# A change to a kernel

A Trainium2 kernel in raw Bass. Each change is traced through the code before it is run; then its result is given, and at the end why.

## The inputs

The reference program's inputs, by name, type and shape:

~~~text
x: float32 [32, 128, 128]
ctx_1024: float32 [32, 128, 128]
mask_BxS2_fk1: float32 [32, 128]
L0_xattn_Wq: float32 [128, 128]
L0_xattn_bq: float32 [128]
L0_xattn_Wk: float32 [128, 128]
L0_xattn_bk: float32 [128]
L0_xattn_Wv: float32 [128, 128]
L0_xattn_bv: float32 [128]
L0_xattn_Wo: float32 [128, 128]
L0_xattn_bo: float32 [128]
L0_ffn_gate_w: float32 [32, 128]
L0_ffn_w1: float32 [32, 128, 96]
L0_ffn_w3: float32 [32, 128, 96]
L0_ffn_w2: float32 [32, 96, 128]
L0_ffn_e_bias: float32 [32]
L1_xattn_Wq: float32 [128, 1024]
L1_xattn_Wk: float32 [128, 1024]
L1_xattn_Wv: float32 [128, 1024]
L1_xattn_Wo: float32 [1024, 128]
L1_ffn_gate_w: float32 [128, 8]
L1_ffn_w1: float32 [8, 128, 64]
L1_ffn_w3: float32 [8, 128, 64]
L1_ffn_w2: float32 [8, 64, 128]
L1_ffn_ws1: float32 [128, 128]
L1_ffn_ws3: float32 [128, 128]
L1_ffn_ws2: float32 [128, 128]
~~~

## The kernel

This version passes the check below. Parts that the changes do not touch are left out, as marked.

~~~python
import concourse.bass as bass
from concourse import mybir
from contextlib import ExitStack
import math
import numpy as np
F32 = mybir.dt.float32
F32R = mybir.dt.float32r
F16 = mybir.dt.float16
I32 = mybir.dt.int32
U32 = mybir.dt.uint32
ACT = mybir.ActivationFunctionType
ALU = mybir.AluOpType
AX = mybir.AxisListType
B, S, D = 32, 128, 128
# ... lines 15 to 17 left out
GB = 4
G = B // GB
EPS = 1e-5
E0, I0, K0 = 32, 96, 4
E1, I1, K1, HS = 8, 64, 2, 128
TINY = 1e-37
LIFT = 64.0
LN_LIFT = math.log(LIFT)
# ... lines 26 to 43 stand in the diff
    lifted = LN_LIFT / scale
    def sb(name, shape, dt=F32):
        return mem.enter_context(nc.sbuf_tensor(f"{name}_a0", shape, dt))
    def sem(name):
        return mem.enter_context(nc.semaphore(f"{name}_a0"))
    ident = const["ident"]
    xhat = sb("xhat", [P, GB, D])
    stats, meanvar = sb("stats", [P, GB, 6]), sb("meanvar", [P, GB, 2])
    vareps, rstd = sb("vareps", [P, GB]), sb("rstd", [P, GB])
    x_hi, x_lo = sb("x_hi", [P, 512], F32R), sb("x_lo", [P, 512], F32R)
    c_hi, c_lo = sb("c_hi", [P, 512], F32R), sb("c_lo", [P, 512], F32R)
    q_hl, k_hl = sb("q_hl", [P, 2, 512], F16), sb("k_hl", [P, 2, 512], F16)
    q_pad, k_x = sb("q_pad", [P, NB0, 4, 4, 512], F16), sb("k_x", [P, NB0, 4, 512], F16)
    nothing, unit = sb("nothing", [1, 1536], F16), sb("unit", [1, 512], F16)
    v_hi, v_lo = sb("v_hi", [P, NB0, GB, H, D0 + 1], F16), sb("v_lo", [P, NB0, GB, H, D0 + 1], F16)
    negmax, negmax_t = sb("negmax", [P, 2, H]), sb("negmax_t", [H, 4, P], F16)
    probs = sb("probs", [P, NPR, 1024])
    p_hi, p_lo = sb("p_hi", [P, RING0, 1024], F16), sb("p_lo", [P, RING0, 1024], F16)
    rden, att, att_t = sb("rden", [P, H]), sb("att", [P, D]), sb("att_t", [P, D])
    narrow_q, narrow_k = dram
    T_BANK, M_BANK, PV, F_BANK = psum[:, 0:4, :], psum[:, 4:6, :], psum[:, 6, :], psum[:, 7, :]
# ... lines 65 to 71 stand in the diff
    s_sc, s_exp_hi, s_plo, s_pv = sem("scores"), sem("exp_hi"), sem("p_lo"), sem("pv")
    s_rden, s_att, s_att_mm, s_att_t, s_out, s_x = (sem(n) for n in ("rden", "att", "att_mm", "att_t", "out", "x"))
# ... lines 74 to 110 stand in the diff
            for s in range(FIRST, LAST):
# ... lines 112 to 125 stand in the diff
                b, j = divmod(s, 2)
                tok = slice(b % GB * P, (b % GB + 1) * P)
                par = b // GB % NB0
                pe.wait_ge(s_row[b % 4], 16 * (b // 4 + 1))
                if s >= 2:
                    pe.wait_ge(s_exp_hi, s - 1)
                for r in (2 * j, 2 * j + 1):
                    last_ = nc.tensor.matmul(T_BANK[:, 2 * (s % 2) + r % 2, :], k_x[:, par, r, tok], q_pad[:, par, r, :, tok],
                                             start=True, stop=True)
                last_.then_inc(s_sc, 1)
            def maxima(s):
                b, j = divmod(s, 2)
                tok = slice(b % GB * P, (b % GB + 1) * P)
                par = b // GB % NB0
# ... lines 140 to 146 stand in the diff
                    for i in range(4):
                        last_ = nc.tensor.matmul(M_BANK[:, r % 2, i * P:(i + 1) * P], q_pad[:, par, r, i, tok],
                                                 k_x[:, par, r, tok], start=True, stop=True)
                last_.then_inc(s_mm, 1)
            def transpose_maxima(b, s):
                pe.wait_ge(s_max, 2 * b + 2)
                if b:
                    pe.wait_ge(s_nmt, b)
                if n := fills_before(s):
                    pe.wait_ge(s_lo, n)
                nc.tensor.transpose(F_BANK[0:H, 0:P], negmax[:, b % 2, :], ident[:]).then_inc(s_nmt_mm, 1)
            def values(s):
# ... lines 159 to 165 stand in the diff
                for r in (2 * j, 2 * j + 1):
                    for i in range(4):
                        h = 4 * r + i
                        o = PV[:, h * (D0 + 1):(h + 1) * (D0 + 1)]
                        q = slice((4 * (r % 2) + i) * P, (4 * (r % 2) + i + 1) * P)
                        hi, lo = v_hi[:, par, b % GB, h, :], v_lo[:, par, b % GB, h, :]
                        nc.tensor.matmul(o, p_hi[:, s % RING0, q], hi, start=True, stop=False)
                        nc.tensor.matmul(o, p_hi[:, s % RING0, q], lo, start=False, stop=False)
                        last_ = nc.tensor.matmul(o, p_lo[:, s % RING0, q], hi, start=False, stop=True)
                last_.then_inc(s_pv, 1)
            def transpose_att(b):
                pe.wait_ge(s_att, b + 1)
                nc.tensor.transpose(ATT_T, att[:, :], ident[:]).then_inc(s_att_mm, 1)
            def project(b):
                pe.wait_ge(s_att_t, b + 1)
# ... lines 181 to 204 stand in the diff
                else:
                    w_hi, w_lo = w["wv"]
                    for t in range(GB):
                        o, tok = F_BANK[:, t * D:(t + 1) * D], slice(t * P, (t + 1) * P)
                        nc.tensor.matmul(o, c_hi[:, tok], w_hi[:, :], start=True, stop=False)
                        nc.tensor.matmul(o, c_hi[:, tok], w_lo[:, :], start=False, stop=False)
                        last_ = nc.tensor.matmul(o, c_lo[:, tok], w_hi[:, :], start=False, stop=True)
                last_.then_inc(s_fill, 1)
            for s in range(FIRST, LAST):
                even = s % 2 == 0
                if 0 <= s < NP:
                    scores(s)
                if even and 0 <= s - 3 < NP:
                    values(s - 3)
                if even and 0 <= s + LM0 - 2 < NP:
                    transpose_maxima((s + LM0 - 2) // 2, s)
                if 0 <= s + LM0 < NP:
                    maxima(s + LM0)
                if not even and 0 <= s - 5 < NP:
                    project((s - 5) // 2)
                if fill_of(s):
                    fill(s)
                if not even and 0 <= s - 3 < NP:
                    values(s - 3)
                if even and 0 <= s - 4 < NP:
                    transpose_att((s - 4) // 2)
# ... lines 231 to 243 stand in the diff
                        act.wait_ge(s_spill_k, 16 * g)
                    nc.scalar.activation((q_hl, k_hl)[m][:, 0, :], F_BANK, ACT.Identity,
                                         bias=w["bias"][:, m:m + 1]).then_inc(s_hi, 1)
                else:
                    if g >= NB0:
                        act.wait_ge(s_pv, 8 * (g - NB0) + 8)
                    nc.scalar.activation(v_hi[:, g % NB0, :, :, 0:D0].rearrange("p j h d -> p (j h) d"),
                                         F_BANK.rearrange("p (h d) -> p h d", d=D0), ACT.Copy).then_inc(s_hi, 1)
            act.wait_ge(s_set, 1)
            for s in range(FIRST, LAST):
                even = s % 2 == 0
                if not even and 0 <= s - 5 < NP:
# ... lines 256 to 259 left out
                    nc.scalar.activation(att_t[:, :], ATT_T, ACT.Copy).then_inc(s_att_t, 1)
                if 0 <= s < NP:
                    act.wait_ge(s_sc, s + 1)
# ... lines 263 to 269 left out
                if fill_of(s):
                    fill(s)
        @block.vector
        def _(dve):
            def statistics(g, t):
                if g == 1 and t == 0:
                    dve.wait_ge(const["s_rest"], 32)
                if g and t == 0:
                    dve.wait_ge(s_mv, g)
                last_ = nc.vector.bn_stats(stats[:, t, :], x_all[:, (g * GB + t) * D:(g * GB + t + 1) * D])
                if t == GB - 1:
                    last_.then_inc(s_stats, 1)
            def aggregate(g):
                dve.wait_ge(s_stats, g + 1)
                if g:
                    dve.wait_ge(s_xhat, g)
                for t in range(GB):
# ... lines 287 to 300 stand in the diff
                else:
                    last_ = nc.vector.tensor_tensor(
                        v_lo[:, g % NB0, :, :, 0:D0].rearrange("p j h d -> p (j h) d"),
                        F_BANK.rearrange("p (h d) -> p h d", d=D0),
                        v_hi[:, g % NB0, :, :, 0:D0].rearrange("p j h d -> p (j h) d"), ALU.subtract)
                last_.then_inc(s_lo, 1)
            def maxima(s):
# ... lines 308 to 311 left out
                nc.vector.tensor_reduce(negmax[:, b % 2, 8 * j:8 * j + 8], M_BANK.rearrange("p r (i k) -> p (r i) k", k=P),
                                        AX.X, ALU.max, negate=True).then_inc(s_max, 1)
            def turned_maxima(b):
# ... lines 315 to 317 left out
                nc.vector.tensor_single_scalar(negmax_t[:, b % 4, :], F_BANK[0:H, 0:P], lifted, ALU.add).then_inc(s_nmt, 1)
            def normalise(b):
# ... lines 320 to 325 left out
                nc.vector.tensor_tensor(att[:, :].rearrange("p (h d) -> p h d", d=D0), o[:, :, 0:D0],
                                        rden[:, :].unsqueeze(2).broadcast_to([P, H, D0]),
                                        ALU.mult).then_inc(s_att, 1)
            def add(b):
                dve.wait_ge(s_out, b + 1)
                x_b = x_all[:, b * D:(b + 1) * D]
                nc.vector.tensor_tensor(x_b, OUT, x_b, ALU.add).then_inc(s_x, 1)
# ... lines 333 to 343 stand in the diff
                if even and 0 <= s - 4 < NP:
                    normalise((s - 4) // 2)
                if even and 0 <= s + LM0 - 2 < NP:
                    turned_maxima((s + LM0 - 2) // 2)
                if not even and 0 <= s - 5 < NP:
                    add((s - 5) // 2)
                if 0 <= s + LM0 < NP:
# ... lines 351 to 358 stand in the diff
                    aggregate(1)
                g, at = divmod(s + 27, 8)
                if 2 <= g < G and at < GB:
                    statistics(g, at)
                if 2 <= g < G and at == GB:
                    aggregate(g)
        @block.gpsimd
        def _(pool):
            def deviation(g):
                pool.wait_ge(s_mv, g + 1)
                nc.gpsimd.tensor_tensor(vareps[:, :], meanvar[:, :, 1], const["eps"][:, :].broadcast_to([P, GB]),
                                        ALU.add).then_inc(s_rstd, 1)
                pool.wait_ge(s_rstd, 2 * g + 1)
                nc.gpsimd.tensor_tensor(rstd[:, :], vareps[:, :], const["power"][:, :].broadcast_to([P, GB]),
                                        ALU.pow).then_inc(s_rstd, 1)
# ... lines 374 to 380 stand in the diff
                    last_.then_inc(s_xhat, 1)
            deviation(0)
            for n in range(GB):
                normal(0, n)
            for s in range(FIRST, LAST):
# ... lines 386 to 394 left out
                if 0 <= s < NP:
# ... lines 396 to 400 left out
LM1 = 4
def work1(s):
# ... lines 403 to 420 left out
    if s % 2 == 0 and 0 <= s - 4 < 2 * B:
        head.append(("out", (s - 4) // 2))
    if s % 2 == 0 and 0 <= s + 2 < 2 * B:
        tail.append(("nmt", (s + 2) // 2))
    if 0 <= s - 2 < 2 * B:
        tail.append(("att", s - 2))
    for kind, lag in (("y", 13), ("l", 14), ("m", 17)):
# ... lines 428 to 431 left out
    g, at = divmod(s + 21, 8)
# ... lines 433 to 442 left out
def attention1(nc, mem, psum, x_all, const, w, rows_y, chosen, kept, gate, y, comb_t):
    NP = 2 * B
# ... lines 445 to 448 left out
    def sb(name, shape, dt=F32):
        return mem.enter_context(nc.sbuf_tensor(f"{name}_a1", shape, dt))
    def sem(name):
        return mem.enter_context(nc.semaphore(f"{name}_a1"))
    ident, sel, mask = const["ident"], w["sel"], const["mask"]
    keys, vals = kept
    xhat = sb("xhat", [P, GB, D])
    stats, meanvar = sb("stats", [P, GB, 6]), sb("meanvar", [P, GB, 2])
    vareps, invdev, rstd = sb("vareps", [P, GB]), sb("invdev", [P, GB]), sb("rstd", [P, GB])
    x_hi, x_lo = sb("x_hi", [P, 512], F16), sb("x_lo", [P, 512], F16)
# ... lines 459 to 466 left out
    T_BANK, M_BANK, PV = psum[:, 0:2, :], psum[:, 2:4, :], psum[:, 4:6, 0:4 * (HD + 1)]
    SHARED = [psum[:, 6 + n, :] for n in range(RING1)]
    s_set, s_stats, s_mv, s_var, s_rstd, s_xhat = (sem(n) for n in ("set", "stats", "mv", "var", "rstd", "xhat"))
    s_keys, s_vals = [sem(f"keys{n}") for n in range(2)], [sem(f"vals{n}") for n in range(2)]
    s_full, s_upper, s_free = ([sem(f"{n}{i}") for i in range(RING1)] for n in ("full", "upper", "free"))
    s_mm, s_max, s_sc, s_exp, s_pv = (sem(n) for n in ("max_mm", "max", "scores", "exp", "pv"))
    s_den, s_rden, s_att = sem("den"), sem("rden"), sem("att")
    s_fetch, s_add, s_whole = [sem(f"fetch{n}") for n in range(NF1)], sem("add"), sem("whole")
# ... lines 475 to 480 left out
    s_stats2, s_mv2, s_rstd2, s_xhat2, s_choice, s_comb = (
        sem(n) for n in ("stats2", "mv2", "rstd2", "xhat2", "choice", "comb"))
    def lane(part, i):
        return slice(part * 512 + i * P, part * 512 + (i + 1) * P)
    with nc.Block() as block:
        @block.sync
        def _(sp):
            for g in range(G):
                if g >= 2:
                    sp.wait_ge(s_sc, 8 * (g - 2) + 8)
# ... lines 491 to 498 left out
        def _(pe):
# ... lines 500 to 502 left out
            def scores(s):
# ... lines 504 to 508 left out
                for i in range(4):
                    ch = 4 * j + i
                    for hi_q, hi_k in ((True, True), (False, True), (True, False)):
                        for part in range(2):
                            rows = slice(64 * part, 64 * part + 64)
# ... lines 514 to 516 left out
                    for part in range(2):
                        rows = slice(64 * part, 64 * part + 64)
                        last_ = nc.tensor.matmul(T_BANK[:, part, i * P:(i + 1) * P], sel[rows, ch, :],
                                                 negmax_t[rows, b % 2, :], start=False, stop=True)
                last_.then_inc(s_sc, 1)
            def maxima(s):
# ... lines 523 to 527 left out
                if s:
                    pe.wait_ge(s_max, s)
                for i in range(4):
                    for part in range(2):
                        rows = slice(64 * part, 64 * part + 64)
# ... lines 533 to 535 left out
            def values(s):
# ... lines 537 to 541 left out
                if s:
                    pe.wait_ge(s_att, s)
# ... lines 544 to 549 left out
            def shared(item):
# ... lines 551 to 559 left out
                elif kind == "q":
                    await_free(("x", (n[0], 0)))
                    w_hi, w_lo = w["wq"]
# ... lines 563 to 583 left out
                elif kind == "nmt":
                    pe.wait_ge(s_max, 2 * n + 2)
                    last_ = nc.tensor.transpose(o[:, 0:P], negmax[:, n % 2, :], ident[:])
                elif kind == "att":
                    b, j = divmod(n, 2)
                    pe.wait_ge(s_att, n + 1)
# ... lines 590 to 612 left out
        def _(act):
            def exponentials(s):
                act.wait_ge(s_sc, s + 1)
# ... lines 616 to 619 left out
            def shared(item):
# ... lines 621 to 626 left out
                if kind == "x":
                    nc.scalar.activation(x_hi[:, :], o, ACT.Copy).then_inc(s_upper[bank], 1)
                elif kind == "q":
                    if n[0] >= 2:
                        act.wait_ge(s_sc, 8 * (n[0] - 2) + 8)
                    nc.scalar.activation(q_a[:, n[0] % 2, n[1], :], o, ACT.Copy).then_inc(s_upper[bank], 1)
                elif kind == "y":
                    nc.scalar.activation(y[0][:, n * 512:(n + 1) * 512], o, ACT.Copy).then_inc(s_upper[bank], 1)
# ... lines 635 to 645 left out
                elif kind == "nmt":
                    if n >= 2:
                        act.wait_ge(s_sc, 2 * (n - 2) + 2)
                    nc.scalar.activation(negmax_t[:, n % 2, :], o[:, 0:P], ACT.Copy).then_inc(s_free[bank], 1)
                else:
# ... lines 651 to 654 left out
                    nc.scalar.activation(att_t[:, 512 * j:512 * j + 512], o, ACT.Copy).then_inc(s_free[bank], 1)
# ... lines 656 to 663 left out
        def _(dve):
# ... lines 665 to 708 left out
            def maxima(s):
# ... lines 710 to 715 left out
                nc.vector.tensor_reduce(out, M_BANK.rearrange("p a (i k) -> p a i k", k=P), AX.X, ALU.max,
                                        negate=True).then_inc(s_max, 1)
            def attention_out(s):
# ... lines 719 to 729 left out
                nc.vector.tensor_tensor(dst, o[:, :, :, 0:HD], rden[:, :, :].unsqueeze(3).broadcast_to([P, 2, 4, HD]),
                                        ALU.mult).then_inc(s_att, 1)
# ... lines 732 to 806 left out
        def _(pool):
            def normal(g):
                pool.wait_ge(s_mv, g + 1)
                nc.gpsimd.tensor_tensor(vareps[:, :], meanvar[:, :, 1], const["eps"][:, :].broadcast_to([P, GB]),
                                        ALU.add).then_inc(s_var, 1)
                pool.wait_ge(s_var, g + 1)
                nc.gpsimd.tensor_tensor(invdev[:, :], vareps[:, :], const["power"][:, :].broadcast_to([P, GB]),
# ... lines 814 to 821 left out
                for t in range(GB):
                    last_ = nc.gpsimd.tensor_scalar(xhat[:, t, :], x_all[:, (g * GB + t) * D:(g * GB + t + 1) * D],
# ... lines 824 to 831 left out
            def normal2(g):
                pool.wait_ge(s_mv2, g + 1)
                nc.gpsimd.tensor_tensor(vareps2[:, :], meanvar2[:, :, 1], const["eps"][:, :].broadcast_to([P, GB]),
                                        ALU.add).then_inc(s_rstd2, 1)
                pool.wait_ge(s_rstd2, 2 * g + 1)
                nc.gpsimd.tensor_tensor(rstd2[:, :], vareps2[:, :], const["power"][:, :].broadcast_to([P, GB]),
# ... lines 838 to 842 left out
                for t in range(GB):
                    last_ = nc.gpsimd.tensor_scalar(xhat2[:, t, :], x_all[:, (g * GB + t) * D:(g * GB + t + 1) * D],
                                                    meanvar2[:, t, 0:1], rstd2[:, t:t + 1], ALU.subtract, ALU.mult)
                last_.then_inc(s_xhat2, 1)
            for b in range(GB + 1):
                for k in range(K0):
                    fetch(b, k)
            normal(0)
            for s in range(FIRST, LAST):
                g, at = divmod(s + 21, 8)
# ... lines 853 to 858 stand in the diff
                if s % 8 == 3 and 0 <= (s - 11) // 8 < G:
                    normal2((s - 11) // 8)
def plain_view(t):
    return t.bitcast(F32) if t.dtype == F32R else t
def layer0_weights(nc, mem, bank, const, w, raw, s_raw):
    s_mm, s_hi, s_lo = (mem.enter_context(nc.semaphore(n)) for n in ("turned", "split_hi", "split_lo"))
    with nc.Block() as block:
        split = [("wq", P), ("wk", P), ("wv", P), ("gate", E0)]
        @block.tensor
        def _(pe):
            pe.wait_ge(s_raw, 16 * 10)
            for n, (name, rows) in enumerate(split + [("wo", P)]):
                nc.tensor.transpose(bank[n][:, 0:rows], raw[name], const["ident"][0:rows, 0:rows]).then_inc(s_mm, 1)
            pe.wait_ge(s_hi, 5)
            nc.tensor.matmul(bank[5][0:1, 0:D], raw["bv"], w["wo"][:, :], start=True, stop=True).then_inc(s_mm, 1)
        @block.scalar
        def _(act):
            for n, (name, width) in enumerate(split):
                act.wait_ge(s_mm, n + 1)
                nc.scalar.activation(w[name][0][:, :], bank[n][:, 0:width], ACT.Copy).then_inc(s_hi, 1)
            act.wait_ge(s_mm, 5)
            nc.scalar.activation(w["wo"][:, :], bank[4][:, 0:P], ACT.Copy).then_inc(s_hi, 1)
        @block.vector
        def _(dve):
            for n, (name, width) in enumerate(split):
                dve.wait_ge(s_hi, n + 1)
                nc.vector.tensor_tensor(w[name][1][:, :], bank[n][:, 0:width], plain_view(w[name][0][:, :]),
                                        ALU.subtract).then_inc(s_lo, 1)
# ... lines 887 to 889 left out
STRIDE = B * S + TILE
TILES = B * S * K0 // TILE + E0
PAIRS = TILES // 2
REC = 4 * I0 + 2 * D
def experts0(nc, mem, psum, x_all, ctx_all, const, w, a, dram, chosen, later, kept, last):
    rows_x, rows_y = dram
    keys, vals = kept
    ident = const["ident"]
    def sb(name, shape, dt=F32):
        return mem.enter_context(nc.sbuf_tensor(f"{name}_x0", shape, dt))
    def sem(name):
        return mem.enter_context(nc.semaphore(f"{name}_x0"))
# ... lines 902 to 908 left out
    s_scatter, s_zero, s_late = [sem("scatter0"), sem("scatter1")], sem("zero"), sem("late")
    with ExitStack() as routing:
        def rt(name, shape, dt=F32):
            return routing.enter_context(nc.sbuf_tensor(f"{name}_r0", shape, dt))
        def rsem(name):
            return routing.enter_context(nc.semaphore(f"{name}_r0"))
# ... lines 915 to 925 left out
        xhat = rt("xhat", [P, GB, D])
        rows = rt("rows", [P, 2, GB, 2, D], F16)
# ... lines 928 to 934 left out
        slots, index = rt("slots", [P, GB, 8]), rt("index", [P, B, K0], U32)
# ... lines 936 to 944 left out
        s_stats, s_mv, s_rstd, s_xhat, s_hi, s_lo = (rsem(n) for n in ("stats", "mv", "rstd", "xhat", "hi", "lo"))
        s_turn, s_turned, s_logit, s_score, s_mark, s_sum, s_rank, s_placed, s_index = (
            rsem(n) for n in ("turn", "turned", "logit", "score", "mark", "sum", "rank", "placed", "index"))
# ... lines 948 to 960 left out
        c_hi, c_lo = rt("c_hi", [P, 512], F16), rt("c_lo", [P, 512], F16)
# ... lines 962 to 974 left out
        with nc.Block() as block:
# ... lines 976 to 1007 left out
            def _(pe):
# ... lines 1009 to 1041 left out
                def logits(g):
                    pe.wait_ge(s_lo, g + 1)
# ... lines 1044 to 1092 left out
            def _(act):
                def split(n, views):
                    src, hi, _ = views
                    act.wait_ge(s_raw[n], 16)
                    nc.scalar.activation(hi, src, ACT.Copy).then_inc(s_split, 1)
# ... lines 1098 to 1103 left out
                def upper_rows(g):
# ... lines 1105 to 1108 left out
                    nc.scalar.activation(rows[:, g % 2, :, 0, :], xhat[:, :, :], ACT.Copy).then_inc(s_hi, 1)
                def grades(g):
# ... lines 1111 to 1113 left out
                    nc.scalar.activation(turned[:, g % 2, :, :, :].rearrange("p t h n -> p (t h n)"), XT[g % 2][:, :],
                                         ACT.Copy).then_inc(s_turned, 1)
# ... lines 1116 to 1118 left out
                def keep(g, first, last):
                    for at in range(first, last):
# ... lines 1121 to 1123 left out
                        if kind == "c":
                            nc.scalar.activation(c_hi[:, :], o, ACT.Copy).then_inc(s_kv_hi, 1)
# ... lines 1126 to 1136 left out
                        else:
                            if g and n % 4 == 0:
                                act.wait_ge(s_k_out[n // 4], 16 * g)
                            nc.scalar.activation(k_out[:, n // 4, 0, n % 4, :], o, ACT.Copy).then_inc(s_kv_hi, 1)
                nc.scalar.activation(ident16[:, :], ident[:, :], ACT.Copy).then_inc(s_set, 1)
                masked(0)
                act.wait_ge(s_table, 32)
                nc.scalar.activation(half[:, :], table[:, 0:192], ACT.Copy).then_inc(s_set, 1)
# ... lines 1145 to 1166 left out
            def _(dve):
# ... lines 1168 to 1185 left out
                def normal(g):
                    dve.wait_ge(s_rstd, 2 * g + 2)
                    if g:
                        dve.wait_ge(s_lo, g)
# ... lines 1190 to 1194 left out
                def lower_rows(g):
                    dve.wait_ge(s_hi, g + 1)
                    nc.vector.tensor_tensor(rows[:, g % 2, :, 1, :], xhat[:, :, :], rows[:, g % 2, :, 0, :],
                                            ALU.subtract).then_inc(s_lo, 1)
                def choose(g):
# ... lines 1200 to 1225 left out
                    nc.vector.tensor_tensor(placed[:, :, :], RK[g % 2].rearrange("p (t e) -> p t e", e=E0),
                                            EBASE.unsqueeze(1).broadcast_to([P, GB, E0]), ALU.add).then_inc(s_placed, 1)
# ... lines 1228 to 1243 left out
                def split(n, views):
                    src, hi, lo = views
                    dve.wait_ge(s_split, n + 1)
                    nc.vector.tensor_tensor(lo, src, hi, ALU.subtract).then_inc(s_parted, 1)
                def lower(g, first, last):
                    for at in range(first, last):
# ... lines 1250 to 1252 left out
                        hi, lo = (c_hi[:, :], c_lo[:, :]) if kind == "c" else (k_out[:, n // 4, 0, n % 4, :], k_out[:, n // 4, 1, n % 4, :])
                        nc.vector.tensor_tensor(lo, o, hi, ALU.subtract).then_inc(s_kv_lo, 1)
# ... lines 1255 to 1286 left out
                nc.vector.tensor_copy(tiles16[:, :], tiles_col[:, :].broadcast_to([E0, P])).then_inc(s_listed, 1)
# ... lines 1288 to 1305 left out
            def _(pool):
                def reciprocal_deviation(g):
# ... lines 1308 to 1310 left out
                    nc.gpsimd.tensor_tensor(vareps[:, g % 2, :], meanvar[:, g % 2, :, 1],
                                            const["eps"][:, :].broadcast_to([P, GB]), ALU.add).then_inc(s_rstd, 1)
                    pool.wait_ge(s_rstd, 2 * g + 1)
                    nc.gpsimd.tensor_tensor(rstd[:, g % 2, :], vareps[:, g % 2, :],
                                            const["power"][:, :].broadcast_to([P, GB]), ALU.pow).then_inc(s_rstd, 1)
# ... lines 1316 to 1318 left out
                for g in range(G):
# ... lines 1320 to 1322 left out
                    pool.wait_ge(s_lo, g + 1)
                    for t in range(GB):
                        for k in range(K0):
                            nc.gpsimd.indirect_dma_start(
                                rows_x, bass.IndirectOffsetOnAxis(ap=index[:, g * GB + t, k:k + 1], axis=0),
                                rows[:, g % 2, t, :, :].rearrange("p h d -> p (h d)"), None).then_inc(s_scatter[g % 2], 16)
    LAG = 2
    with ExitStack() as tiles:
        def tl(name, shape, dt=F32):
            return tiles.enter_context(nc.sbuf_tensor(f"{name}_t0", shape, dt))
        def tsem(name):
            return tiles.enter_context(nc.semaphore(f"{name}_t0"))
# ... lines 1335 to 1349 left out
        with nc.Block() as block:
# ... lines 1351 to 1377 left out
            def _(pe):
# ... lines 1379 to 1391 left out
                def up(q):
# ... lines 1393 to 1397 left out
                    for bank, first, s_done, s_free in ((GT, 0, s_gate, s_silu), (UP, 2 * I0, s_up, s_hid)):
                        if q >= 2:
                            pe.wait_ge(s_free, q - 1)
                        for i in range(2):
                            o = bank[q % 2][0:I0, i * TILE:(i + 1) * TILE]
                            hi = record_flat[:, first:][:, bass.ds(at[q, i], I0)]
                            lo = record_flat[:, first + I0:][:, bass.ds(at[q, i], I0)]
# ... lines 1405 to 1408 left out
                def down(q):
# ... lines 1410 to 1412 left out
                    for i in range(2):
                        hi = record_flat[0:I0, 4 * I0:][:, bass.ds(at[q, i], D)]
                        lo = record_flat[0:I0, 4 * I0 + D:][:, bass.ds(at[q, i], D)]
# ... lines 1416 to 1433 left out
            def _(act):
                def finish(q):
# ... lines 1436 to 1438 left out
                    nc.scalar.activation(result[:, q % 2, :, :].rearrange("p i d -> p (i d)"), Y[q % 2][:, :],
                                         ACT.Copy).then_inc(s_result, 1)
# ... lines 1441 to 1443 left out
                for q in range(PAIRS + LAG + 1):
# ... lines 1445 to 1451 left out
                    if q % 4 == 2 and 8 <= q < 8 + 4 * len(uppers):
                        act.wait_ge(s_last, 16 * 8)
                        src, hi = uppers[q // 4 - 2]
                        nc.scalar.activation(hi, src, ACT.Copy).then_inc(s_last_hi, 1)
                    if q < PAIRS:
# ... lines 1457 to 1459 left out
                        nc.scalar.activation(h_hi[:, q % 3, :], hidden[:, q % 2, :], ACT.Copy).then_inc(s_hh, 1)
            @block.vector
            def _(dve):
# ... lines 1463 to 1469 left out
                for q in range(PAIRS):
# ... lines 1471 to 1478 left out
                    if q % 4 == 0 and 12 <= q < 12 + 4 * len(lowers):
                        dve.wait_ge(s_last_hi, q // 4 - 2)
                        src, hi = uppers[q // 4 - 3]
# ... lines 1482 to 1492 left out
WRING = 5
def ffn1(nc, mem, bank, x_all, w, y, comb_t, out):
    def sb(name, shape, dt=F32):
        return mem.enter_context(nc.sbuf_tensor(f"{name}_f1", shape, dt))
    def sem(name):
        return mem.enter_context(nc.semaphore(f"{name}_f1"))
    gate_act, hidden = sb("gate_act", [P, 2, 512]), sb("hidden", [P, 3, 512])
    weighted = sb("weighted", [P, 3, 512])
    w_hi, w_lo = sb("w_hi", [P, WRING, 512], F16), sb("w_lo", [P, WRING, 512], F16)
    s_g, s_silu, s_u, s_cm, s_a, s_wh, s_wl, s_y, s_x, s_hid = (
        sem(n) for n in ("gate_mm", "silu", "up_mm", "comb_mm", "weighed", "weighed_hi", "weighed_lo", "down", "x", "hid"))
    s_store = sem("store")
    GATE, UP, CB, YB = [bank[0], bank[1]], [bank[2], bank[3]], [bank[4], bank[5]], [bank[6], bank[7]]
    ROUTED = CHUNKS - 1
# ... lines 1507 to 1509 left out
    with nc.Block() as block:
        @block.tensor
        def _(pe):
            def up(n):
# ... lines 1514 to 1517 left out
                for (hi, lo), dst, done in ((w["w1"], GATE[n % 2], s_g), (w["w3"], UP[n % 2], s_u)):
# ... lines 1519 to 1522 left out
                    nc.tensor.matmul(dst, hi[:, a], y[1][:, cols], start=False, stop=True).then_inc(done, 1)
# ... lines 1524 to 1528 left out
            def down(n):
                g, k = units[n]
                hi, lo = w["w2"]
# ... lines 1532 to 1549 left out
        def _(act):
            def upper(n):
# ... lines 1552 to 1554 left out
                if k < ROUTED:
                    act.wait_ge(s_a, shares(n) + 1)
                    src = weighted[:, n % 3, :]
                else:
                    act.wait_ge(s_hid, n + 1)
                    src = hidden[:, n % 3, :]
                nc.scalar.activation(w_hi[:, n % WRING, :], src, ACT.Copy).then_inc(s_wh, 1)
# ... lines 1562 to 1570 left out
        def _(dve):
            def add(g):
                dve.wait_ge(s_y, CHUNKS * g + CHUNKS)
                rows = x_all[:, g * 512:(g + 1) * 512]
                nc.vector.tensor_tensor(rows, YB[g % 2], rows, ALU.add).then_inc(s_x, 1)
# ... lines 1576 to 1590 left out
        def _(pool):
            for n, (g, k) in enumerate(units):
                pool.wait_ge(s_wh, n + 1)
                src = weighted if k < ROUTED else hidden
# ... lines 1595 to 1597 left out
        def _(sp):
            for g in range(G):
                sp.wait_ge(s_x, g + 1)
                sp.dma_start(out[:, g * GB:(g + 1) * GB, :],
                             x_all[:, g * GB * D:(g + 1) * GB * D].rearrange("p (b d) -> p b d", d=D)).then_inc(s_store, 16)
            sp.wait_ge(s_store, 16 * G)
def program(nc, a, out, spill, lists, kept):
    with ExitStack() as mem:
        def sb(name, shape, dt=F32):
            return mem.enter_context(nc.sbuf_tensor(name, shape, dt))
        psum = mem.enter_context(nc.psum_tensor("psum", [P, 8, 512], F32))
        bank = [psum[:, i, :] for i in range(8)]
        x_all = sb("x_all", [P, B * D])
        ctx_all = sb("ctx_all", [P, B * D])
        const = {
            "ident": sb("ident", [P, P]), "power": sb("power", [P, 1]), "ones": sb("ones", [P, P]), "eps": sb("eps", [P, 1]),
            "mask": sb("mask", [P, B]), "unit": sb("unit", [P, H]),
# ... lines 1615 to 1617 left out
        chosen = {"row": sb("chosen_row", [P, B, K0], U32), "share": sb("chosen_share", [P, B, K0])}
        s_in, s_mk = (mem.enter_context(nc.semaphore(n)) for n in ("inputs", "mask_tr"))
        bo0 = sb("bo0", [P, D])
        const["s_power"] = mem.enter_context(nc.semaphore("power_set"))
        maskt = sb("mask_rows", [B, P])
        const["s_rest"] = mem.enter_context(nc.semaphore("inputs_rest"))
        s_raw = mem.enter_context(nc.semaphore("raw_in"))
        bias0 = sb("bias0", [P, 2])
        first = ExitStack()
        raw0 = {n: first.enter_context(nc.sbuf_tensor(f"raw_{n}", s, F32))[:, :]
                for n, s in (("wq", [P, P]), ("wk", [P, P]), ("wv", [P, P]), ("wo", [P, P]), ("gate", [E0, P]), ("bv", [P, 1]),
                             ("bo", [1, D]))}
        with nc.Block() as block:
            @block.sync
            def _(sp):
                def rows(t, first, last):
                    return t[:, first * D:last * D].rearrange("p (b d) -> p b d", d=D)
                x_rows, ctx_rows = a["x"].rearrange("b s d -> s b d"), a["ctx_1024"].rearrange("b s d -> s b d")
                sp.dma_start(rows(x_all, 0, GB), x_rows[:, 0:GB, :]).then_inc(s_in, 16)
                for dst, src in ((const["ident"][:, :], a["c_ident"]), (raw0["wq"], a["L0_xattn_Wq"]),
                                 (raw0["wk"], a["L0_xattn_Wk"]), (raw0["wv"], a["L0_xattn_Wv"]),
                                 (raw0["wo"], a["L0_xattn_Wo"]), (raw0["gate"], a["L0_ffn_gate_w"]),
                                 (raw0["bv"], a["L0_xattn_bv"].unsqueeze(1)), (raw0["bo"], a["L0_xattn_bo"].unsqueeze(0)),
                                 (bias0[:, 0:1], a["L0_xattn_bq"].unsqueeze(1)), (bias0[:, 1:2], a["L0_xattn_bk"].unsqueeze(1))):
                    sp.dma_start(dst, src).then_inc(s_raw, 16)
                for dst, src in ((rows(ctx_all, 0, GB), ctx_rows[:, 0:GB, :]), (maskt[:, :], a["mask_BxS2_fk1"]),
# ... lines 1644 to 1650 stand in the diff
                pe.wait_ge(s_in, 16 * 4)
                nc.tensor.transpose(bank[0][:, 0:B], maskt[:, :], const["ident"][0:B, 0:B]).then_inc(s_mk, 1)
            @block.vector
            def _(dve):
                nc.vector.memset(const["eps"][:, :], EPS)
                nc.vector.memset(const["unit"][:, :], 1.0)
# ... lines 1657 to 1660 left out
                nc.vector.memset(const["power"][:, :], -0.5).then_inc(const["s_power"], 1)
                dve.wait_ge(s_mk, 1)
                nc.vector.tensor_copy(const["mask"][:, :], bank[0][:, 0:B])
        with ExitStack() as scope:
            def sc(name, shape, dt=F32):
                return scope.enter_context(nc.sbuf_tensor(name, shape, dt))
# ... lines 1667 to 1673 stand in the diff
        last = {n: (at(f"{n}f_hi", [P, NF]), at(f"{n}f_lo", [P, NF])) for n in ("w1", "w3", "w2")}
        last |= {"gate": (at("gate1_hi", [P, E1]), at("gate1_lo", [P, E1])), "pick": at("pick1", [P, CHUNKS, P])}
        attending = ExitStack()
        later = {"wq": tuple(attending.enter_context(nc.sbuf_tensor(f"wq1_{n}", [P, H * D1], F16)) for n in ("hi", "lo")),
                 "wo": attending.enter_context(nc.sbuf_tensor("wo1", [P, H * D1 // P, D], F32)),
                 "sel": attending.enter_context(nc.sbuf_tensor("sel1", [P, 8, P], F16))}
        with ExitStack() as scope:
            experts0(nc, scope, psum, x_all, ctx_all, const, {"gate": gate0}, a, lists, chosen, later, kept, last)
        comb_t = attending.enter_context(nc.sbuf_tensor("comb_t", [P, B * S], F16))
        halves = ctx_all[:, :].bitcast(F16)
        y = halves[:, 0:B * S], halves[:, B * S:2 * B * S]
        with ExitStack() as scope:
            attention1(nc, scope, psum, x_all, const, later, lists[1], chosen, kept, last["gate"], y, comb_t)
        with ExitStack() as scope:
            ffn1(nc, scope, bank, x_all, last, y, comb_t, out.rearrange("b s d -> s b d"))
        attending.close()
def constants():
    f = np.float32
    ident = np.eye(P, dtype=f)
    rows = np.arange(P)
    sel1 = np.zeros((P, 8, P), f)
    for m in range(8):
        sel1[rows % 64 == m, m, :] = 1
# ... lines 1697 to 1702 left out
    route[:, 0:128] = rows[:, None] < rows[None, :]
# ... lines 1704 to 1713 left out
def kernel(**inputs):
# ... lines 1715 to 1720 left out
    out = nc.dram_tensor("out", (B, S, D), F32, kind="ExternalOutput").ap()
    spill = (nc.dram_tensor("narrow_q", (2, P, 2, 512), F16, kind="Internal").ap(),
             nc.dram_tensor("narrow_k", (2, P, 2, 512), F16, kind="Internal").ap())
    kept = (nc.dram_tensor("keys1", (G, 2, P, 2, 4, 512), F16, kind="Internal").ap(),
            nc.dram_tensor("values1", (G, 2, P, 2, H, D1 + 1), F32, kind="Internal").ap())
    lists = (nc.dram_tensor("rows_x", (E0 * STRIDE + TILE, 2 * D), F16, kind="Internal").ap(),
             nc.dram_tensor("rows_y", (TILES * TILE, D), F32, kind="Internal").ap())
# ... lines 1728 to 1730 left out
~~~

## The check

Each version is built for the chip and then run in the instruction-level simulator with its race detector on. The run must end, and the outputs must be finite and agree with the reference within bounds. A version can fail by a data race, a semaphore race, a deadlock, NaN or inf, wrong values, a read of memory that it has not written, or a refusal by the build. The simulator fills memory that was never written with NaN and refuses most reads of bytes that still belong to an earlier tile.

## Change 1, to the kernel above

~~~diff
--- before.py
+++ after.py
@@ -26,18 +26,21 @@
 NONE = -1e30
 LM0 = 6
 RING0 = 4
-FILL0 = 16
+FILL0 = 18
+ORDER0 = "ckxqv"
 NPR = 3
 NB0 = 3
 SPREADS = 13
 def fill_of(s):
     g, at = divmod(s + FILL0, 8)
     if at < 5 and 0 <= g < G:
-        return g, at
+        return g, ORDER0[at], 5 * g + at
     return None
+def fills_to(g, kind):
+    return 5 * g + ORDER0.index(kind) + 1
 def fills_before(s):
     return sum(1 for t in range(-FILL0, s) if fill_of(t))
-def attention0(nc, mem, psum, x_all, ctx_all, const, w, dram):
+def attention0(nc, mem, psum, x_all, ctx_all, const, w, dram, ctx_rows):
     NP = 2 * B
     FIRST, LAST = -FILL0, NP + 5
     scale = float(np.float32(1.0) / np.sqrt(np.float32(D0)))
@@ -65,7 +68,7 @@
     ATT_T, OUT = PV[:, 144:272], PV[:, 272:400]
     s_set, s_stats, s_mv, s_rstd, s_xhat = (sem(n) for n in ("set", "stats", "mv", "rstd", "xhat"))
     s_fill, s_hi, s_lo = sem("fill"), sem("hi"), sem("lo")
-    s_spill_q, s_spill_k, s_spread = sem("spill_q"), sem("spill_k"), sem("spread")
+    s_spill_q, s_spill_k, s_spread = sem("spill_q"), sem("spill_k"), [sem(f"spread_{n}") for n in range(2)]
     s_row = [sem(f"row_{n}") for n in range(4)]
     s_clear, s_unit = sem("clear"), sem("unit")
     s_mm, s_max, s_nmt_mm, s_nmt = sem("max_mm"), sem("max"), sem("nmt_mm"), sem("nmt")
@@ -74,37 +77,41 @@
     with nc.Block() as block:
         @block.sync
         def _(sp):
+            def late_context():
+                rest = ctx_all[:, GB * D:B * D].rearrange("p (b d) -> p b d", d=D)
+                sp.dma_start(rest, ctx_rows[:, GB:B, :]).then_inc(const["s_rest"], 16)
             def spill_queries(g):
-                sp.wait_ge(s_lo, 5 * g + 3)
-                if g >= 2:
-                    sp.wait_ge(s_spread, SPREADS * 16 * (g - 1))
+                sp.wait_ge(s_lo, fills_to(g, "q"))
                 sp.dma_start(narrow_q[g % 2], q_hl[:, :, :]).then_inc(s_spill_q, 16)
             def spill_keys(g):
-                sp.wait_ge(s_lo, 5 * g + 4)
+                sp.wait_ge(s_lo, fills_to(g, "k"))
+                if g >= 2:
+                    sp.wait_ge(s_spread[g % 2], SPREADS * 16 * (g // 2))
                 sp.dma_start(narrow_k[g % 2], k_hl[:, :, :]).then_inc(s_spill_k, 16)
             def spread_queries(g):
-                if g and g < NB0:
-                    sp.wait_ge(s_clear, g + 1)
+                if g < NB0:
+                    sp.wait_ge(s_clear, g + 2)
                 sp.wait_ge(s_spill_q, 16 * g + 16)
-                if g >= NB0:
-                    sp.wait_ge(s_sc, 8 * (g - NB0) + 8)
                 halves = narrow_q[g % 2].rearrange("(r i d) l n -> i (d l) r n", r=4, i=4)
                 for i in range(4):
                     for t in range(2):
-                        sp.dma_start(q_pad[32 * i + t:32 * i + 32:2, g % NB0, :, i, :], halves[i]).then_inc(s_spread, 16)
+                        sp.dma_start(q_pad[32 * i + t:32 * i + 32:2, g % NB0, :, i, :], halves[i]).then_inc(s_spread[g % 2], 16)
                 others = q_pad[3:4, g % NB0, :, 1:4, :].rearrange("o r i n -> o r (i n)")
-                sp.dma_start(others, nothing[:, :].unsqueeze(1).broadcast_to([1, 4, 1536])).then_inc(s_spread, 16)
+                sp.dma_start(others, nothing[:, :].unsqueeze(1).broadcast_to([1, 4, 1536])).then_inc(s_spread[g % 2], 16)
             def spread_keys(g):
                 sp.wait_ge(s_spill_k, 16 * g + 16)
+                if g >= NB0:
+                    sp.wait_ge(s_sc, 8 * (g - NB0) + 8)
                 halves = narrow_k[g % 2].rearrange("(r p) l n -> l p r n", p=32)
                 for t in range(4):
                     skip = int(t == 3)
-                    sp.dma_start(k_x[t + 4 * skip::4, g % NB0, :, :], halves[t % 2, skip:32]).then_inc(s_spread, 16)
+                    sp.dma_start(k_x[t + 4 * skip::4, g % NB0, :, :], halves[t % 2, skip:32]).then_inc(s_spread[g % 2], 16)
             def maxima_row(b):
                 sp.wait_ge(s_nmt, b + 1)
                 tok = slice(b % GB * P, (b % GB + 1) * P)
                 row = q_pad[3:4, b // GB % NB0, :, :, tok].rearrange("o r i n -> o (r i) n")
                 sp.dma_start(row, negmax_t[:, b % 4, :]).then_inc(s_row[b % 4], 16)
+            late_context()
             sp.wait_ge(s_clear, 1)
             sp.dma_start(k_x[3:4, :, :, :].rearrange("o b r n -> o (b r) n"),
                          unit[:, :].unsqueeze(1).broadcast_to([1, 4 * NB0, 512])).then_inc(s_unit, 16)
@@ -112,14 +119,13 @@
                 if s % 2 == 0 and 0 <= s + LM0 - 2 < NP:
                     maxima_row((s + LM0 - 2) // 2)
                 g, at = divmod(s + FILL0, 8)
+                if at == 1 and 0 <= g < G:
+                    spill_keys(g)
                 if at == 3 and 0 <= g < G:
                     spill_queries(g)
+                    spread_keys(g)
                 if at == 4 and 0 <= g < G:
-                    spill_keys(g)
-                if at == 5 and 0 <= g < G:
                     spread_queries(g)
-                if at == 6 and 0 <= g < G:
-                    spread_keys(g)
         @block.tensor
         def _(pe):
             def scores(s):
@@ -140,7 +146,7 @@
                 if s == 0:
                     pe.wait_ge(s_unit, 16)
                 if s % 8 == 0:
-                    pe.wait_ge(s_spread, SPREADS * 16 * (s // 8 + 1))
+                    pe.wait_ge(s_spread[s // 8 % 2], SPREADS * 16 * (s // 16 + 1))
                 if s >= 1:
                     pe.wait_ge(s_max, s)
                 for r in (2 * j, 2 * j + 1):
@@ -159,7 +165,7 @@
                 b, j = divmod(s, 2)
                 par = b // GB % NB0
                 if s % 8 == 0:
-                    pe.wait_ge(s_lo, 5 * (s // 8) + 5)
+                    pe.wait_ge(s_lo, fills_to(s // 8, "v"))
                 pe.wait_ge(s_plo, s + 1)
                 if j == 0 and b:
                     pe.wait_ge(s_x, b)
@@ -181,24 +187,23 @@
                 nc.tensor.matmul(OUT, att_t[:, :], w["wo"][:, :], start=True, stop=False)
                 nc.tensor.matmul(OUT, const["ones"][:, :], w["bo"][:, :], start=False, stop=True).then_inc(s_out, 1)
             def fill(s):
-                g, kind = fill_of(s)
-                n = 5 * g + kind
+                g, kind, n = fill_of(s)
                 if n:
                     pe.wait_ge(s_lo, n)
                 b = (s + LM0 - 2) // 2
                 if 0 <= b < B:
                     pe.wait_ge(s_nmt, b + 1)
-                if kind == 0:
+                if kind == "x":
                     pe.wait_ge(s_xhat, g + 1)
-                if kind == 1 and g == 1:
+                if kind == "c" and g == 1:
                     pe.wait_ge(const["s_rest"], 32)
-                if kind < 2:
+                if kind in "xc":
                     for t in range(GB):
-                        src = xhat[:, t, :] if kind == 0 else ctx_all[:, (g * GB + t) * D:(g * GB + t + 1) * D]
+                        src = xhat[:, t, :] if kind == "x" else ctx_all[:, (g * GB + t) * D:(g * GB + t + 1) * D]
                         last_ = nc.tensor.transpose(F_BANK[:, t * P:(t + 1) * P], src, ident[:])
-                elif kind < 4:
-                    w_hi, w_lo = w["wq" if kind == 2 else "wk"]
-                    m_hi, m_lo = (x_hi, x_lo) if kind == 2 else (c_hi, c_lo)
+                elif kind in "qk":
+                    w_hi, w_lo = w["wq" if kind == "q" else "wk"]
+                    m_hi, m_lo = (x_hi, x_lo) if kind == "q" else (c_hi, c_lo)
                     nc.tensor.matmul(F_BANK, w_hi[:, :], m_hi[:, :], start=True, stop=False)
                     nc.tensor.matmul(F_BANK, w_hi[:, :], m_lo[:, :], start=False, stop=False)
                     last_ = nc.tensor.matmul(F_BANK, w_lo[:, :], m_hi[:, :], start=False, stop=True)
@@ -231,13 +236,12 @@
         @block.scalar
         def _(act):
             def fill(s):
-                g, kind = fill_of(s)
-                n = 5 * g + kind
+                g, kind, n = fill_of(s)
                 act.wait_ge(s_fill, n + 1)
-                if kind < 2:
-                    nc.scalar.activation((x_hi if kind == 0 else c_hi)[:, :], F_BANK, ACT.Copy).then_inc(s_hi, 1)
-                elif kind < 4:
-                    m = kind - 2
+                if kind in "xc":
+                    nc.scalar.activation((x_hi if kind == "x" else c_hi)[:, :], F_BANK, ACT.Copy).then_inc(s_hi, 1)
+                elif kind in "qk":
+                    m = "qk".index(kind)
                     if g and m == 0:
                         act.wait_ge(s_spill_q, 16 * g)
                     if g and m == 1:
@@ -287,14 +291,13 @@
                     last_ = nc.vector.bn_aggr(meanvar[:, t, :], stats[:, t, :])
                 last_.then_inc(s_mv, 1)
             def lower(s):
-                g, kind = fill_of(s)
-                n = 5 * g + kind
+                g, kind, n = fill_of(s)
                 dve.wait_ge(s_hi, n + 1)
-                if kind < 2:
-                    hi, lo = (x_hi, x_lo) if kind == 0 else (c_hi, c_lo)
+                if kind in "xc":
+                    hi, lo = (x_hi, x_lo) if kind == "x" else (c_hi, c_lo)
                     last_ = nc.vector.tensor_tensor(lo[:, :], F_BANK, hi[:, :].bitcast(F32), ALU.subtract)
-                elif kind < 4:
-                    m = kind - 2
+                elif kind in "qk":
+                    m = "qk".index(kind)
                     t = (q_hl, k_hl)[m]
                     last_ = nc.vector.scalar_tensor_tensor(t[:, 1, :], F_BANK, w["bias"][:, m:m + 1], t[:, 0, :],
                                                            ALU.add, ALU.subtract)
@@ -333,11 +336,10 @@
             for n in range(GB):
                 statistics(0, n)
             aggregate(0)
-            nc.vector.memset(nothing[:, :], 0.0)
-            nc.vector.memset(unit[:, :], 1.0)
-            nc.vector.memset(q_pad[:, 0, :, :, :], 0.0).then_inc(s_clear, 1)
             nc.vector.memset(v_lo[:, :, :, :, D0], 0.0)
             nc.vector.memset(v_hi[:, :, :, :, D0], 1.0).then_inc(s_set, 1)
+            nc.vector.memset(nothing[:, :], 0.0)
+            nc.vector.memset(unit[:, :], 1.0).then_inc(s_clear, 1)
             dve.wait_ge(s_set, 1)
             for s in range(FIRST, LAST):
                 even = s % 2 == 0
@@ -351,8 +353,8 @@
                     maxima(s + LM0)
                 if fill_of(s):
                     lower(s)
-                if s in (-15, -13):
-                    nc.vector.memset(q_pad[:, (1 if s == -15 else 2), :, :, :], 0.0).then_inc(s_clear, 1)
+                if s in (-18, -14, -12):
+                    nc.vector.memset(q_pad[:, (-18, -14, -12).index(s), :, :, :], 0.0).then_inc(s_clear, 1)
                 if s == -12:
                     for n in range(GB):
                         statistics(1, n)
@@ -374,7 +376,7 @@
             def normal(g, t):
                 pool.wait_ge(s_rstd, 2 * g + 2)
                 if g:
-                    pool.wait_ge(s_fill, 5 * (g - 1) + 1)
+                    pool.wait_ge(s_fill, fills_to(g - 1, "x"))
                 last_ = nc.gpsimd.tensor_scalar(xhat[:, t, :], x_all[:, (g * GB + t) * D:(g * GB + t + 1) * D],
                                                 meanvar[:, t, 0:1], rstd[:, t:t + 1], ALU.subtract, ALU.mult)
                 if t == GB - 1:
@@ -853,6 +855,10 @@
                 if 1 <= g < G:
                     for k in (0, 1) if at % 2 == 0 else (2, 3):
                         if g * GB + at // 2 > GB:
+                            if k % 2 == 0 and 0 <= s - 1 < NP:
+                                pool.wait_ge(s_max, min(s + LM1, NP))
+                            elif 0 <= s - 1 < NP:
+                                pool.wait_ge(s_att, s)
                             fetch(g * GB + at // 2, k)
                 if s % 8 == 5 and 1 <= (s + 11) // 8 < G:
                     normal((s + 11) // 8)
@@ -1644,7 +1650,6 @@
                                  (const["low_comb1"][:, :], a["c_low_comb1"])):
                     sp.dma_start(dst, src).then_inc(s_in, 16)
                 sp.dma_start(rows(x_all, GB, B), x_rows[:, GB:B, :]).then_inc(const["s_rest"], 16)
-                sp.dma_start(rows(ctx_all, GB, B), ctx_rows[:, GB:B, :]).then_inc(const["s_rest"], 16)
             @block.tensor
             def _(pe):
                 pe.wait_ge(s_raw, 16 * 10)
@@ -1667,7 +1672,7 @@
             w = {n: (sc(f"{n}0_hi", [P, P], F32R), sc(f"{n}0_lo", [P, P], F32R)) for n in ("wq", "wk", "wv")}
             w |= {"wo": sc("wo0", [P, D]), "bias": bias0, "bo": bo0, "gate": gate0}
             layer0_weights(nc, scope, bank, const, w, raw0, s_raw)
-            attention0(nc, scope, psum, x_all, ctx_all, const, w, spill)
+            attention0(nc, scope, psum, x_all, ctx_all, const, w, spill, a["ctx_1024"].rearrange("b s d -> s b d"))
         first.close()
         def at(name, shape, dt=F16):
             return mem.enter_context(nc.sbuf_tensor(name, shape, dt))
~~~

### Trace

1. Hunks in order.
- H1: `FILL0` 16 to 18, `ORDER0 = "ckxqv"`, `fill_of` returns a triple, `fills_to`, and a new `ctx_rows` argument.
- H2: `s_spread` becomes two semaphores.
- H3: on sync, `late_context` is added, the spill and spread waits are moved, and the clear counts change.
- H4: the sync loop runs keys before queries.
- H5: the PE wait on `s_spread`.
- H6: the PE `values` wait.
- H7-H9: PE, ACT and DVE fills keyed by letter.
- H10-H11: memset order and the places of the `q_pad` clears.
- H12: the Pool `xhat` reuse wait.
- H13: Pool waits in `attention1` before `fetch`.
- H14-H15: the context DMA leaves the first block and the call passes `ctx_rows`.

2. H1 timing. A fill of group g runs at s = 8g-18+at: c 8g-18, k 8g-17, x 8g-16, q 8g-15, v 8g-14. The count n is 5g+at, so `fills_to` gives c 5g+1, k 5g+2, x 5g+3, q 5g+4, v 5g+5. The triple is truthy even for g=0, at=0, so `fills_before` still counts. Old x ran at 8g-16 too, so its step has not moved.

3. Fill operands. Does k find c? Fill k waits `s_lo` n=5g+1, which is c's lower half. q waits 5g+3, which is x's lower half. v waits 5g+4, and `c_hi` still holds group g. Next, c(g+1) overwrites `c_hi` on ACT only after `s_fill` 5g+6, whose transposes follow v(g)'s matmuls on PE, where matmuls complete in order (the Trainium skill's TensorE page). `x_hi` follows the same way after q. `m = "qk".index(kind)` keeps bias column 0 for q and 1 for k.

4. F_BANK against the turned maxima. At even s, PE issues `transpose_maxima` after `s_lo` `fills_before(s)`, then the fill waits `s_nmt` b+1 with b=(s+4)//2. DVE runs `turned_maxima` before `lower(s)`. At odd s, b is the previous step's. Every fill is kept apart from the transpose in the bank.

5. `s_spread`. Per group: 4*2+1 query DMAs plus 4 key DMAs = 13 = `SPREADS`, so 208. PE waits at s=0: `[0]` 208; s=8: `[1]` 208; s=16: `[0]` 416; s=56: `[1]` 832. Could group g+2's increments fill group g's count? `spill_keys(g)` for g=2 waits `[0]` 208, for g=3 `[1]` 208, for g=7 `[1]` 624, and the spreads of that parity are issued later on the same queue. No foreign increment can meet a wait.

6. The removed wait in `spill_queries`. Is narrow_q[g%2] still being read by group g-2? `spill_keys(g)` at at==1 precedes it and waits for all 13 spreads of g-2, query reads included. Likewise `spread_queries` lost its `s_sc` wait, but `spread_keys(g)` at at==3 waits 8*(g-3)+8 first, so `q_pad` and `k_x` of group g-3 have been read by the scores. Each score waited its `s_row`, so the row DMAs into partition 3 have landed too. Both removed waits are covered.

7. ACT side of the spill buffers: q waits `s_spill_q` 16g and k waits `s_spill_k` 16g before refilling `q_hl` or `k_hl`. Sync waits 5g+4 and 5g+2 in `s_lo`, after both halves. The Internal DRAM is read only after 16g+16.

8. Clears. DVE writes `nothing` and `unit`, count 1; then q_pad 0, 1, 2 at s=-18, -14, -12 give 2, 3, 4. `spread_queries(g)` for g<3 waits g+2 = 2, 3, 4. DVE is strict FIFO, so `nothing` lies before `unit`'s increment. The unit DMA waits 1; `nothing` is first read after 2. The earlier `s_set` covers both value columns, and ACT writes only `0:D0`. No access to `q_pad` can come ahead of its clear: the first spread, then `maxima_row(0)` at s=-4, follow it.

9. `s_rest`. One 16 comes from the x DMA in the first block, one from `late_context`, the first sync instruction of the attention block. Both waits (DVE statistics g=1 at s=-12; PE fill c g=1 at s=-10) ask 32, the whole total, so neither DMA can stand in for the other. Does group 0 read context early? Fill c at s=-18 reads columns 0:512, loaded under `s_in` and waited as 16*4 in the first block. The late DMA writes 512 onward. Shapes: [128, 28, 128] on both sides.

10. Deadlock over v, now two steps earlier. At ACT step 8g-14, `act.wait_ge(s_pv, 8 * (g - NB0) + 8)` asks 8g-16, so `values(8g-17)`. For g=3 that is values(7) at PE step 10. PE at even s runs `values(s - 3)` before `fill(s)`: values(7) is issued in step 10 ahead of fill v. It needs `s_plo` 8, whose producer lines are left out, and the exponentials of step 7, already past on ACT. Last, g=7: values(39) at step 42, the same way. The margin is none in program order, but it closes.

11. Sync order. For g=3, sync at s=9 waits `s_sc` 8, scores(7); its row for b=3 was issued at s=2. q's `s_lo` 19 needs PE step 9, whose scores(9) needs row 4, issued at s=4. `maxima(24)` at PE step 18 needs spreads issued at sync steps 9 and 10. No cycle appears.

12. Pool in layer 0: `xhat` is rewritten after `s_fill` 5(g-1)+3, x's transposes at PE step 8g-24, the same step as formerly. DVE `aggregate(1)` at -12 needs only group 0's `s_xhat`. The Pool loop's schedule lines are left out.

13. H13. At Pool step s the fetch is for b=(s+21)//2. k=0 or 2 waits `s_max` s+4, maxima through s+3; k=1 or 3 waits `s_att` s, attention_out(s-1). For s=1: 5 and 1; s=25: 29 and 25; the last, s=50: 54 and 50, below NP=64. Each semaphore rises by one per s, as the PE waits `s_max, s` and `s_att, s` show. Can the wait close a cycle? The batch fetched belongs at s about 2b, some 20 steps ahead of its scores, while maxima run 4 ahead. `normal(g)` at s=8g-11 then waits for attention_out(8g-12), and the maxima of group g start at 8g-4. The PE turn of "nmt" at step s itself asks `s_max` s+4, so that count is met around step s. A cycle would need DVE or PE to wait, before attention_out(s-1), for a fetch or other Pool work issued at Pool step s or later; the DVE and work lines that decide it are left out, and the printed ones show slack.

14. Names: `ctx_rows` is passed at the one call, and `kind in "xc"` takes single letters. No new compute operand type and no SBUF growth; one more semaphore.

15. Weighing. Reuse of DRAM, `q_pad` and `k_x` is covered by sync queue order plus waits. The riskiest new access is the spill into narrow_q without its own wait, closed by `sp.wait_ge(s_spread[g % 2], SPREADS * 16 * (g // 2))` in `spill_keys`. The residual doubt is a cycle through the new Pool waits, whose far side is unseen. The forecast is a pass.

Verdict before the run: it passes the check (chance of passing: 81 in 100).

### Result

The version passed the check. It also gave the right result on a Trainium2 chip.

## Why change 1 passed

A near version failed with a semaphore race:

~~~text
SemaphoreRace: SP (I-177) increments semaphore 118:spread_a0 from 208 to 224 and is not ordered after PE (I-437)'s wait for it >= 208, which can be met by SP (I-160) (incremented it to 64), SP (I-163) (incremented it to 80), SP (I-164) (incremented it to 96), SP (I-165) (incremented it to 112), SP (I-166) (incremented it to 128), SP (I-167) (incremented it to 144), SP (I-168) (incremented it to 160), SP (I-169) (incremented it to 176), SP (I-170) (incremented it to 192), SP (I-171) (incremented it to 208) and also by SP (I-163) (incremented it to 80), SP (I-164) (incremented it to 96), SP (I-165) (incremented it to 112), SP (I-166) (incremented it to 128), SP (I-167) (incremented it to 144), [cut]
~~~

From that version to this one:

~~~diff
--- before.py
+++ after.py
@@ -69,5 +69,5 @@
     s_set, s_stats, s_mv, s_rstd, s_xhat = (sem(n) for n in ("set", "stats", "mv", "rstd", "xhat"))
     s_fill, s_hi, s_lo = sem("fill"), sem("hi"), sem("lo")
-    s_spill_q, s_spill_k, s_spread = sem("spill_q"), sem("spill_k"), sem("spread")
+    s_spill_q, s_spill_k, s_spread = sem("spill_q"), sem("spill_k"), [sem(f"spread_{n}") for n in range(2)]
     s_row = [sem(f"row_{n}") for n in range(4)]
     s_clear, s_unit = sem("clear"), sem("unit")
@@ -87,5 +87,5 @@
                 sp.wait_ge(s_lo, fills_to(g, "k"))
                 if g >= 2:
-                    sp.wait_ge(s_spread, SPREADS * 16 * (g - 1))
+                    sp.wait_ge(s_spread[g % 2], SPREADS * 16 * (g // 2))
                 sp.dma_start(narrow_k[g % 2], k_hl[:, :, :]).then_inc(s_spill_k, 16)
             def spread_queries(g):
@@ -96,7 +96,7 @@
                 for i in range(4):
                     for t in range(2):
-                        sp.dma_start(q_pad[32 * i + t:32 * i + 32:2, g % NB0, :, i, :], halves[i]).then_inc(s_spread, 16)
+                        sp.dma_start(q_pad[32 * i + t:32 * i + 32:2, g % NB0, :, i, :], halves[i]).then_inc(s_spread[g % 2], 16)
                 others = q_pad[3:4, g % NB0, :, 1:4, :].rearrange("o r i n -> o r (i n)")
-                sp.dma_start(others, nothing[:, :].unsqueeze(1).broadcast_to([1, 4, 1536])).then_inc(s_spread, 16)
+                sp.dma_start(others, nothing[:, :].unsqueeze(1).broadcast_to([1, 4, 1536])).then_inc(s_spread[g % 2], 16)
             def spread_keys(g):
                 sp.wait_ge(s_spill_k, 16 * g + 16)
@@ -106,5 +106,5 @@
                 for t in range(4):
                     skip = int(t == 3)
-                    sp.dma_start(k_x[t + 4 * skip::4, g % NB0, :, :], halves[t % 2, skip:32]).then_inc(s_spread, 16)
+                    sp.dma_start(k_x[t + 4 * skip::4, g % NB0, :, :], halves[t % 2, skip:32]).then_inc(s_spread[g % 2], 16)
             def maxima_row(b):
                 sp.wait_ge(s_nmt, b + 1)
@@ -147,5 +147,5 @@
                     pe.wait_ge(s_unit, 16)
                 if s % 8 == 0:
-                    pe.wait_ge(s_spread, SPREADS * 16 * (s // 8 + 1))
+                    pe.wait_ge(s_spread[s // 8 % 2], SPREADS * 16 * (s // 16 + 1))
                 if s >= 1:
                     pe.wait_ge(s_max, s)
~~~

The weakest place is the count of spread DMAs that PE waits for. With `SPREADS = 13`, one group adds 208. In the near version all groups raise one `s_spread`. PE's wait for 208 is meant to count group 0, and the message says that SP (I-177) raises the same semaphore from 208 to 224 without being ordered after that wait. It lists two sets of increments that can meet the wait; the second, cut short in print, begins at I-163 instead of I-160. Group 0's 13 spreads add 208 in all, so I-177, which raises the count past 208, is a spread DMA of group 1. `spill_keys` waits on the spreads only for `g >= 2`, so no wait on `s_spread` holds group 1's spreads behind PE's wait or behind all the increments that it counts.

The passing version gives each parity its own semaphore: `[sem(f"spread_{n}") for n in range(2)]`. Group 1 then cannot touch group 0's count. The next group on the same semaphore, g+2, is held by `sp.wait_ge(s_spread[g % 2], SPREADS * 16 * (g // 2))` in `spill_keys`, ahead of its spreads on the same queue. At g=2 that asks 208 and PE's next even wait asks 416. In addition, the spill waits `s_lo`, so it follows PE's later fills.

The rule on mixed increments is the message's; the DMA page's warning about two DMAs in flight sharing one semaphore supports it.

The trace in hindsight. The forecast was right. Step 5 decided it: the parity split, 208 per group, and the `spill_keys` wait that holds group g+2. Its waits recount correctly: 208, 208, 416 and, at s=56, 832.

Step 13's "some 20 steps ahead of its scores" holds: for s=1 the fetched batch is b=11, whose scores begin at s=21, so 20 steps. Its last case is false: at s=50 b=35 lies beyond B=32. The guard `1 <= g < G` stops the fetches before that: g=(s+21)//8 reaches 8 at s=43, so "the last, s=50" is wrong; the last is s=42, with waits 46 and 42. For the same reason its "`normal(g)` at s=8g-11 then waits for attention_out(8g-12)" holds only for g=2 to 6: at g=1 s is negative, and at g=7 s=45 has no fetch.

Steps 10, 12 and 13 rested partly on left-out lines. The run settles the doubt about a Pool cycle: none occurred.

To carry over. When DMAs of successive groups raise one semaphore that another engine waits on by count, check that every later group's increment is ordered after that wait or after the increments that it counts; alternating semaphores help only if reuse of each is held back by a wait.
